# A change to a kernel

A Trainium2 kernel in raw Bass. Each change is traced through the code before it is run; then its result is given, and at the end why.

## The inputs

From the reference program:

~~~python
kernel_name = 'mk_early_fusion_d1_tok_img768_r4_7822e2'
~~~

The reference program's inputs, by name, type and shape:

~~~text
x: float32 [32, 3, 224, 224]
txt: float32 [32, 128, 192]
L0_tok_W_lin: float32 [192, 768]
L0_tok_b_lin: float32 [192]
L0_tok_cls_token: float32 [1, 192]
L0_attn_qkv_w: float32 [3, 192, 192]
L0_attn_c_proj_w: float32 [192, 192]
L0_ffn_shared_gate: float32 [192, 384]
L0_ffn_shared_up: float32 [192, 384]
L0_ffn_shared_down: float32 [384, 192]
L0_ffn_routed_gate: float32 [3, 192, 384]
L0_ffn_routed_up: float32 [3, 192, 384]
L0_ffn_routed_down: float32 [3, 384, 192]
L0_ffn_router_w: float32 [192, 3]
L0_ffn_routing_bias: float32 [3]
~~~

## The kernel

This version passes the check below. Parts that the changes do not touch are left out, as marked.

~~~python
from contextlib import ExitStack
import concourse.bass as bass
from concourse import mybir
F32 = mybir.dt.float32
F32R = mybir.dt.float32r
I32 = mybir.dt.int32
ALU = mybir.AluOpType
ACT = mybir.ActivationFunctionType
AX_X = mybir.AxisListType.X
BATCH, CHANNELS, IMAGE = 32, 3, 224
GRID = 14
PATCH = IMAGE // GRID
PATCH_DIM = CHANNELS * PATCH * PATCH
PATCHES = GRID * GRID
TXT, DIM = 128, 192
HEADS, HEAD_DIM = 12, 16
EXPERTS, INNER = 3, 384
FFNS = EXPERTS + 1
TOKENS = 1 + PATCHES + TXT
LN_EPS, RMS_EPS, ATTN_SCALE = 1e-5, 1.1920928955078125e-07, 0.12
RSQRT_MAGIC = 0x5F3759DF
RSQRT_STEPS = 11
P = 128
KT = PATCH_DIM // P
TILES = 3
PATCHES0 = PATCHES - P
REAL0 = PATCHES0 + 1
COLS0 = REAL0 + 1
COLS = COLS0 + 2 * P
TILE_AT = [0, COLS0, COLS0 + P]
TILE_COLS = [COLS0, P, P]
QK = 2 * DIM
REST = DIM - P
WIDE = DIM + REST
PAIRS = HEADS // 2
GROUP = 4
GROUPS = HEADS // GROUP
SLOT = 32
P_COLS = COLS + 3 * P
W_QKV, W_PROJ, W_FFN = 0, 3 * DIM, 4 * DIM
W_ROUTER = W_FFN + FFNS * 2 * INNER
R_COLS = EXPERTS + EXPERTS % 2
W_ALL = W_ROUTER + R_COLS
CHUNKS = INNER // P
UNITS = FFNS * CHUNKS
PE_ORDER = """
# ... lines 47 to 54 left out
ACT_ORDER = """
# ... lines 56 to 60 left out
DVE_ORDER = """
# ... lines 62 to 73 left out
def named(step):
    name = step.rstrip("0123456789")
    return (name, int(step[len(name):] or 0)) if name != "h" else (step, 0)
class Signal:
    def __init__(self, sem, per_batch):
        self.sem, self.per_batch = sem, per_batch
    def at(self, batch, count):
        return self.per_batch * batch + count
def later(batch):
    return not (isinstance(batch, int) and batch == 0)
def build(nc, xp, txt, w_tok, bias, cls, w_a, w_b, w_down, b_router, rot_cos, rot_sin,
          mask0, mask1, identity, out):
    with ExitStack() as ctx:
        def sb(name, shape, dt=F32):
            return ctx.enter_context(nc.sbuf_tensor(name, shape, dt))
        def signal(name, per_batch):
            return Signal(ctx.enter_context(nc.semaphore(name)), per_batch)
        ident = sb("ident", [P, P])
        ident_r = sb("ident_r", [P, P], F32R)
        bias_rows = sb("bias_rows", [P, DIM])
        router_bias = sb("router_bias", [P, EXPERTS])
        cos_t = sb("cos_t", [P, TILES, HEAD_DIM])
        sin_t = sb("sin_t", [P, TILES, HEAD_DIM // 2])
        causal0 = sb("causal0", [REAL0, COLS0])
        causal1 = sb("causal1", [P, P])
        w_tok_s = sb("w_tok_s", [P, KT, DIM])
        wa_hi = sb("wa_hi", [P, W_ALL], F32R)
        wa_lo = sb("wa_lo", [P, W_ALL], F32R)
        wb = sb("wb", [P, W_ALL], F32R)
        w_down_s = sb("w_down_s", [P, UNITS, DIM])
        x_s = sb("x_s", [P, KT, PATCHES])
        h0 = sb("h0", [P, TILES, DIM])
        stats = sb("stats", [P, TILES, 6])
        mean_var = sb("mean_var", [P, TILES, 2])
        rstd = sb("rstd", [P, 4, TILES])
        x_n = sb("x_n", [P, TILES, WIDE])
        xt = sb("xt", [P, 4, COLS], F32R)
# ... lines 111 to 116 left out
        v_ones = sb("v_ones", [P, TILES, HEADS, SLOT])
        residual = sb("residual", [P, TILES, DIM])
        qt = sb("qt", [P, PAIRS, COLS], F32R)
        kt = sb("kt", [P, PAIRS, COLS], F32R)
        probs = sb("probs", [P, 2 * GROUP, P_COLS])
        y_cols = sb("y_cols", [P, GROUPS, COLS])
        row_sum = sb("row_sum", [P, TILES, HEADS])
        y_rows = sb("y_rows", [P, TILES, WIDE])
        yt = sb("yt", [P, 4, COLS], F32R)
# ... lines 126 to 130 left out
        xt2 = sb("xt2", [P, 4, COLS], F32R)
# ... lines 132 to 135 left out
        ht = sb("ht", [P, 2, CHUNKS, COLS])
        o = sb("o", [P, TILES, DIM])
        ps = ctx.enter_context(nc.psum_tensor("ps", [P, 8, 512], F32))
        GATE, UP, DOWN = 5, 6, 7
        s_const = ctx.enter_context(nc.semaphore("constants_loaded"))
        RAW = 4
        s_raw = [ctx.enter_context(nc.semaphore(f"raw_weights_{j}_loaded")) for j in range(RAW)]
        s_down = ctx.enter_context(nc.semaphore("raw_down_loaded"))
        s_split = ctx.enter_context(nc.semaphore("weights_split"))
        s_clear = ctx.enter_context(nc.semaphore("buffers_cleared"))
        s_halve = ctx.enter_context(nc.semaphore("down_halved"))
        x_loaded = signal("x_loaded", 16)
        txt_loaded = signal("txt_loaded", 16)
        stored = signal("stored", 64)
        embedded = signal("embedded", 2)
        n1_turned = signal("n1_turned", 2)
        qk_done = signal("qk_done", 3)
# ... lines 153 to 186 left out
        rot_ready = signal("rot_ready", 2)
        qk_lo = signal("qk_lo", 2)
        kt_kept = signal("kt_kept", PAIRS)
        masked_a = signal("masked_a", PAIRS)
        masked_b = signal("masked_b", PAIRS)
        y_ready = signal("y_ready", 1)
        yt_lo = signal("yt_lo", 2)
# ... lines 194 to 201 left out
        chain2 = signal("chain2", 1 + 3 + RSQRT_STEPS + 8)
        def shaped(view, dims, offset=0):
            return bass.AP(view.tensor, view.offset + offset, [list(view.ap[0]), *dims])
        def f32(view):
            return view.bitcast(F32)
        def hi_lo(a, part):
            first, step = ((0, 2), (0, 3))[a] if part == 0 else ((1, 2), (1, 1))[a]
            return shaped(qk_split[a][:], [[4 * HEAD_DIM, TILES * HEADS], [step * HEAD_DIM, 2], [1, HEAD_DIM]],
                          first * HEAD_DIM)
# ... lines 211 to 215 left out
        def turns(engine, turn):
            turn(-1, True, False, False)
            turn(0, True, True, False)
            turn(1, True, True, True)
            with engine.Fori(2, BATCH - 1) as i:
                turn(i, True, True, True)
            turn(BATCH - 1, False, True, True)
            turn(BATCH, False, False, True)
        @block.sync
        def _(sp):
            sp.dma_start(w_tok_s[:], w_tok).then_inc(s_const, 16)
            sp.dma_start(x_s[:], xp[0]).then_inc(x_loaded.sem, 16)
            sp.dma_start(bias_rows[:], bias.partition_broadcast(P)).then_inc(s_const, 16)
            sp.wait_ge(s_clear, 1)
            sp.dma_start(h0[REAL0 - 1:REAL0, 0, :], cls).then_inc(s_const, 16)
            sp.dma_start(h0[:, 2, :], txt[0]).then_inc(txt_loaded.sem, 16)
            sp.dma_start(ident[:], identity).then_inc(s_const, 16)
            sp.dma_start(cos_t[:], rot_cos).then_inc(s_const, 16)
            sp.dma_start(sin_t[:], rot_sin).then_inc(s_const, 16)
            sp.dma_start(causal0[:], mask0).then_inc(s_const, 16)
            sp.dma_start(causal1[:], mask1).then_inc(s_const, 16)
            sp.dma_start(router_bias[:], b_router.partition_broadcast(P)).then_inc(s_const, 16)
            for j in range(RAW):
                if j >= 2:
                    sp.wait_ge(s_split, 4 * (j - 1))
                sp.dma_start(raw_a[j], w_a[:, j * piece:(j + 1) * piece]).then_inc(s_raw[j], 16)
                sp.dma_start(raw_b[j], w_b[:, j * piece:(j + 1) * piece]).then_inc(s_raw[j], 16)
            sp.dma_start(w_down_s[:], w_down).then_inc(s_down, 16)
            def turn(i, s1, s2, s3):
                b1, b2, b3 = i + 1, i, i - 1
                if s1 and s2:
                    sp.wait_ge(res_kept.sem, res_kept.at(b2, 1))
                    sp.wait_ge(n1_applied.sem, n1_applied.at(b2, 1))
                    sp.dma_start(h0[:, 2, :], txt[b1]).then_inc(txt_loaded.sem, 16)
                if s1 and not (isinstance(i, int) and b1 + 1 >= BATCH):
                    sp.wait_ge(embedded.sem, embedded.at(b1, 2))
                    sp.dma_start(x_s[:], xp[b1 + 1]).then_inc(x_loaded.sem, 16)
                if s3:
                    sp.wait_ge(summed.sem, summed.at(b3, 2 * FFNS))
                    sp.dma_start(out[b3, 1:REAL0, :], o[0:PATCHES0, 0, :]).then_inc(stored.sem, 16)
                    sp.dma_start(out[b3, 0:1, :], o[PATCHES0:REAL0, 0, :]).then_inc(stored.sem, 16)
                    sp.dma_start(out[b3, REAL0:REAL0 + P, :], o[:, 1, :]).then_inc(stored.sem, 16)
                    sp.dma_start(out[b3, REAL0 + P:TOKENS, :], o[:, 2, :]).then_inc(stored.sem, 16)
            turn(-1, True, False, False)
            turn(0, True, True, False)
            turn(1, True, True, True)
            with sp.Fori(2, BATCH - 2) as i:
                turn(i, True, True, True)
            turn(BATCH - 2, True, True, True)
            turn(BATCH - 1, False, True, True)
            turn(BATCH, False, False, True)
            sp.wait_ge(stored.sem, stored.at(BATCH - 1, 64))
        @block.tensor
        def _(pe):
            def mm(dst, lhs, rhs, first, last):
                return nc.tensor.matmul(dst, lhs, rhs, start=first, stop=last)
            def turned(dst, src):
                return nc.tensor.transpose(dst, src, ident[0:src.shape[0], 0:src.shape[0]])
            def tile_cols(t):
                return slice(TILE_AT[t], TILE_AT[t] + TILE_COLS[t])
            def row_cols(t):
                return slice(TILE_AT[t], TILE_AT[t] + P)
            def split_by_rows(dst, act_t, cols, w0, w1):
                w = slice(w0, w1)
                mm(dst, act_t[:, 0, cols], wa_hi[:, w], True, False)
                mm(dst, act_t[:, 0, cols], wa_lo[:, w], False, False)
                mm(dst, act_t[:, 1, cols], wa_hi[:, w], False, False)
                mm(dst, act_t[:, 2, cols], wb[:, w], False, False)
                return mm(dst, act_t[:, 3, cols], wb[:, w], False, True)
            def split_by_cols(dst, act_t, w0):
                w = slice(w0, w0 + P)
                mm(dst, wa_hi[:, w], act_t[:, 0, :], True, False)
                mm(dst, wa_hi[:, w], act_t[:, 1, :], False, False)
                mm(dst, wa_lo[:, w], act_t[:, 0, :], False, False)
                mm(dst, wb[:, w], act_t[:, 2, :], False, False)
                return mm(dst, wb[:, w], act_t[:, 3, :], False, True)
            def turn_rows(half, rows, bank, done):
                for t in range(TILES):
                    last = turned(ps[:, bank + half, tile_cols(t)], rows[0:TILE_COLS[t], t, half * P:half * P + P])
                last.then_inc(done.sem, 1)
# ... lines 296 to 312 left out
            def embed(t, b, s2):
                if t == 0:
                    pe.wait_ge(x_loaded.sem, x_loaded.at(b, 16))
                    if s2 and later(b - 1):
                        pe.wait_ge(logit_ready.sem, logit_ready.at(b - 2, 1))
                n = [PATCHES0, P][t]
                at = [0, PATCHES0][t]
                for j in range(KT):
                    last = mm(ps[0:n, 4, t * DIM:(t + 1) * DIM], x_s[:, j, at:at + n], w_tok_s[:, j, :], j == 0, j == KT - 1)
                last.then_inc(embedded.sem, 1)
            def score_a(p, b):
# ... lines 324 to 327 left out
                    pe.wait_ge(exp0_done.sem, exp0_done.at(b, p))
                for j in range(2):
                    r = slice(64 * j, 64 * j + 64)
                    last = mm(ps[0:REAL0, j, 0:COLS], kt[r, p, 0:REAL0], qt[r, p, :], True, True)
                last.then_inc(score0_done.sem, 1)
            def score_b(p, b):
                if p:
                    pe.wait_ge(exp1_done.sem, exp1_done.at(b, p))
                else:
                    pe.wait_ge(qt_kept.sem, qt_kept.at(b, PAIRS))
                    pe.wait_ge(kt_kept.sem, kt_kept.at(b, PAIRS))
                for j in range(2):
                    r = slice(64 * j, 64 * j + 64)
                    mm(ps[:, 2 + j, 0:2 * P], kt[r, p, tile_cols(1)], qt[r, p, TILE_AT[1]:COLS], True, True)
                    last = mm(ps[:, 2 + j, 2 * P:3 * P], kt[r, p, tile_cols(2)], qt[r, p, tile_cols(2)], True, True)
                last.then_inc(score1_done.sem, 1)
            def value(g, b, s1):
                if g == 0:
                    pe.wait_ge(v_kept.sem, v_kept.at(b, 2))
                    if s1:
                        pe.wait_ge(h0_ready.sem, h0_ready.at(b + 1, 2))
                    else:
                        pe.wait_ge(logit_ready.sem, logit_ready.at(b - 1, 1))
                else:
                    pe.wait_ge(y_kept.sem, y_kept.at(b, g))
                pe.wait_ge(masked_a.sem, masked_a.at(b, 2 * g + 2))
                pe.wait_ge(masked_b.sem, masked_b.at(b, 2 * g + 2))
                base = GROUP * (g % 2)
                for t in range(TILES):
                    k = REAL0 if t == 0 else P
                    at = [0, COLS, COLS + 2 * P][t]
                    for j in range(GROUP):
                        last = mm(ps[SLOT * j:SLOT * j + SLOT, 4, TILE_AT[t]:COLS], v_ones[0:k, t, GROUP * g + j, :],
                                  probs[0:k, base + j, at:at + COLS - TILE_AT[t]], t == 0, t == TILES - 1)
                last.then_inc(value_done.sem, 1)
            def y_to_rows(t, b, s1):
# ... lines 364 to 368 left out
                        pe.wait_ge(xt_hi.sem, xt_hi.at(b + 1, 2))
                        pe.wait_ge(xt_lo.sem, xt_lo.at(b + 1, 2))
                for g in range(GROUPS):
                    last = turned(ps[:, t, g * P:(g + 1) * P], y_cols[:, g, row_cols(t)])
                last.then_inc(y_turned.sem, 1)
            def project_qk(t, b, s2):
                if t == 0:
                    pe.wait_ge(xt_hi.sem, xt_hi.at(b, 2))
                    pe.wait_ge(xt_lo.sem, xt_lo.at(b, 2))
                    if s2:
                        pe.wait_ge(y_ready.sem, y_ready.at(b - 1, 1))
                split_by_rows(ps[:, t, 0:QK], xt, row_cols(t), W_QKV, W_QKV + QK).then_inc(qk_done.sem, 1)
            def project_v(b, s2):
                if s2:
                    if later(b):
                        pe.wait_ge(h1_ready.sem, h1_ready.at(b - 1, 1))
                for t in range(TILES):
                    last = split_by_rows(ps[:, 3 + t // 2, (t % 2) * DIM:(t % 2 + 1) * DIM], xt, row_cols(t),
                                         W_QKV + QK, W_QKV + 3 * DIM)
                    if t:
                        last.then_inc(v_done.sem, 1)
            def project_y(b):
                pe.wait_ge(yt_hi.sem, yt_hi.at(b, 2))
                pe.wait_ge(yt_lo.sem, yt_lo.at(b, 2))
                for t in range(TILES):
                    last = split_by_rows(ps[:, 3 + t // 2, (t % 2) * DIM:(t % 2 + 1) * DIM], yt, row_cols(t),
                                         W_PROJ, W_PROJ + DIM)
                    if t:
                        last.then_inc(proj_done.sem, 1)
            def router(b):
                pe.wait_ge(xt2_hi.sem, xt2_hi.at(b, 2))
                pe.wait_ge(xt2_lo.sem, xt2_lo.at(b, 2))
                for t in range(TILES):
                    last = split_by_rows(ps[:, 4, t * R_COLS:(t + 1) * R_COLS], xt2, row_cols(t), W_ROUTER, W_ALL)
                last.then_inc(router_done.sem, 1)
            def gate(k, b):
                if k == 0:
                    pe.wait_ge(xt2_hi.sem, xt2_hi.at(b, 2))
                    pe.wait_ge(xt2_lo.sem, xt2_lo.at(b, 2))
                if k or later(b):
                    pe.wait_ge(gate_used.sem, gate_used.at(b, k))
                w = W_FFN + (k // CHUNKS) * 2 * INNER + (k % CHUNKS) * P
                split_by_cols(ps[:, GATE, 0:COLS], xt2, w).then_inc(gate_done.sem, 1)
            def up(k, b):
                if k == 0:
                    pe.wait_ge(xt2_hi.sem, xt2_hi.at(b, 2))
                    pe.wait_ge(xt2_lo.sem, xt2_lo.at(b, 2))
                if k or later(b):
                    pe.wait_ge(h_ready.sem, h_ready.at(b, k))
                w = W_FFN + (k // CHUNKS) * 2 * INNER + (k % CHUNKS) * P + INNER
                split_by_cols(ps[:, UP, 0:COLS], xt2, w).then_inc(up_done.sem, 1)
            def down(n, b):
# ... lines 421 to 424 left out
                    pe.wait_ge(summed.sem, summed.at(b, n))
                for t in ([0, 1] if n % 2 == 0 else [2]):
                    for c in range(CHUNKS):
                        last = mm(ps[:, DOWN, (t % 2) * DIM:(t % 2 + 1) * DIM], ht[:, e % 2, c, row_cols(t)],
                                  w_down_s[:, CHUNKS * e + c, :], c == 0, c == CHUNKS - 1)
                last.then_inc(down_done.sem, 1)
            def turn(i, s1, s2, s3):
                b1, b2, b3 = i + 1, i, i - 1
                for name in PE_ORDER:
                    step, k = named(name)
                    if step == "qk_turn" and s2:
                        qk_turn(k, b2)
                    if step == "embed" and s1:
                        embed(k, b1, s2)
                    if step == "score_a" and s2:
                        score_a(k, b2)
                    if step == "score_b" and s2:
                        score_b(k, b2)
                    if step == "value" and s2:
                        value(k, b2, s1)
                    if step == "norm1_turn" and s1:
                        pe.wait_ge(n1_applied.sem, n1_applied.at(b1, 1))
                        if s2:
                            pe.wait_ge(exp0_done.sem, exp0_done.at(b2, PAIRS))
                        turn_rows(k, x_n, 0, n1_turned)
                    if step == "y_to_rows" and s2:
                        y_to_rows(k, b2, s1)
                    if step == "y_to_cols" and s2:
                        pe.wait_ge(y_ready.sem, y_ready.at(b2, 1))
                        turn_rows(k, y_rows, 3, yt_turned)
                    if step == "project_y" and s2:
                        project_y(b2)
                    if step == "project_qk" and s1:
                        project_qk(k, b1, s2)
                    if step == "project_v" and s1:
                        project_v(b1, s2)
                    if step == "router" and s2:
                        router(b2)
                    if step == "norm2_turn" and s2:
                        pe.wait_ge(n2_applied.sem, n2_applied.at(b2, 1))
                        if s1:
                            pe.wait_ge(v_kept.sem, v_kept.at(b1, 2))
                        turn_rows(k, x_n2, 3, n2_turned)
                    if step == "gate" and s3:
                        gate(k, b3)
                    if step == "up" and s3:
                        up(k, b3)
                    if step == "down" and s3:
                        down(k, b3)
# ... lines 474 to 478 left out
        def _(act):
            def copy(dst, src):
                return nc.scalar.activation(dst, src, ACT.Copy)
            def apply_norm(dst, src, coef):
                for t in range(TILES):
                    for a, z in ((0, 0), (P, REST)):
                        last = nc.scalar.activation(dst[:, t, a + z:DIM + z], src[:, t, a:DIM], ACT.Identity,
                                                    bias=coef[:, 3, t:t + 1], scale=coef[:, 0, t:t + 1])
                return last
            def turn(i, s1, s2, s3):
                b1, b2, b3 = i + 1, i, i - 1
                for name in ACT_ORDER:
                    step, k = named(name)
                    if step == "residual" and s2:
                        act.wait_ge(h0_ready.sem, h0_ready.at(b2, 2))
                        act.wait_ge(txt_loaded.sem, txt_loaded.at(b2, 16))
                        if later(b2):
                            act.wait_ge(h1_ready.sem, h1_ready.at(b2 - 1, 1))
                        copy(residual[:], h0[:]).then_inc(res_kept.sem, 1)
# ... lines 498 to 540 left out
                            act.wait_ge(value_done.sem, value_done.at(b2, 1))
                    if step == "exp_a" and s2:
                        act.wait_ge(score0_done.sem, score0_done.at(b2, k + 1))
                        nc.scalar.activation(probs[0:REAL0, slot:slot + 2, 0:COLS], ps[0:REAL0, 0:2, 0:COLS],
                                             ACT.Exp, scale=ATTN_SCALE).then_inc(exp0_done.sem, 1)
                    if step == "exp_b" and s2:
                        act.wait_ge(score1_done.sem, score1_done.at(b2, k + 1))
                        nc.scalar.activation(probs[:, slot:slot + 2, COLS:P_COLS], ps[:, 2:4, 0:3 * P],
                                             ACT.Exp, scale=ATTN_SCALE).then_inc(exp1_done.sem, 1)
                    if step == "y_keep" and s2:
                        if k == 0:
# ... lines 552 to 580 left out
        def _(pool):
            def mask_a(p, b):
                slot = (2 * p) % (2 * GROUP)
                pool.wait_ge(exp0_done.sem, exp0_done.at(b, p + 1))
                d0 = probs[0:REAL0, slot:slot + 2, 0:COLS0]
                nc.gpsimd.tensor_tensor(d0, d0, shaped(causal0[:], [[0, 2], [1, COLS0]]), ALU.mult).then_inc(masked_a.sem, 1)
            def mask_b(p, b):
                slot = (2 * p) % (2 * GROUP)
                pool.wait_ge(exp1_done.sem, exp1_done.at(b, p + 1))
                d1 = probs[:, slot:slot + 2, COLS:P_COLS]
                d1 = shaped(d1, [[P_COLS, 2], [2 * P, 2], [1, P]])
                nc.gpsimd.tensor_tensor(d1, d1, shaped(causal1[:], [[0, 2], [0, 2], [1, P]]), ALU.mult).then_inc(masked_b.sem, 1)
            def turn(i, s1, s2, s3):
                if s2:
                    for p in range(PAIRS):
                        mask_a(p, i)
                        mask_b(p, i)
            turns(pool, turn)
        @block.vector
        def _(dve):
            v = nc.vector
            steps = {chain1: 0, chain2: 0}
            def link(chain, instruction):
                steps[chain] += 1
                instruction.then_inc(chain.sem, 1)
            def chained(chain, b):
                if steps[chain] or later(b):
                    dve.wait_ge(chain.sem, chain.at(b, steps[chain]))
# ... lines 609 to 620 left out
            def norm_stats(n, chain, b, st, mv, coef):
                chained(chain, b)
                if n == 1:
                    v.tensor_copy(coef[:, 2, 0:1], st[:, 0, 0:1])
                    for t in range(TILES):
                        last = v.bn_aggr(mv[:, t, :], st[:, t, :])
                    link(chain, last)
                else:
                    link(chain, v.tensor_scalar(coef[:, 1, :], mv[:, :, 1], LN_EPS, None, ALU.add))
            def norm_newton(n, chain, b, mv, coef, ready):
                if n < RSQRT_STEPS:
                    rsqrt_step(n, chain, b, coef[:, 1, :], coef[:, 0, :], coef[:, 2, :])
                else:
                    chained(chain, b)
                    v.scalar_tensor_tensor(out=coef[:, 3, :], in0=mv[:, :, 0], scalar=-1.0, in1=coef[:, 0, :],
                                           op0=ALU.mult, op1=ALU.mult).then_inc(ready.sem, 1)
            def keep_low(h, dst, src_bank, hi_signal, b, lo_signal):
                dve.wait_ge(hi_signal.sem, hi_signal.at(b, h + 1))
                v.tensor_tensor(dst[:, 2 * h + 1, :], ps[:, src_bank + h, 0:COLS], f32(dst[:, 2 * h, :]),
                                ALU.subtract).then_inc(lo_signal.sem, 1)
            def rms_sum(n, b):
                if n == 0:
                    dve.wait_ge(squared.sem, squared.at(b, 1))
                chained(chain1, b)
                if n == 0:
                    link(chain1, v.tensor_reduce(rms[:, 1, :], squares[:], AX_X, ALU.add))
                else:
                    link(chain1, v.tensor_scalar(rms[:, 1, :], rms[:, 1, :], RMS_EPS, None, ALU.add))
# ... lines 649 to 679 left out
            def lo_part(a, b):
                dve.wait_ge(qk_hi.sem, qk_hi.at(b, a + 1))
                hi, lo = f32(hi_lo(a, 0)), hi_lo(a, 1)
                v.tensor_tensor(lo[:, :, 0], normed[a][:], hi[:, :, 0], ALU.subtract).then_inc(qk_lo.sem, 1)
            def router_bias_add(b):
                bias3 = shaped(router_bias[:], [[0, TILES], [1, EXPERTS]])
                raw_logits = shaped(ps[:, 4, 0:1], [[R_COLS, TILES], [1, EXPERTS]])
                dve.wait_ge(router_done.sem, router_done.at(b, 1))
                v.tensor_tensor(logit[:], raw_logits, bias3, ALU.add).then_inc(logit_ready.sem, 1)
# ... lines 689 to 717 left out
            def gate(k, b):
                if k or later(b):
                    dve.wait_ge(h_ready.sem, h_ready.at(b, k))
                dve.wait_ge(tanh_done.sem, tanh_done.at(b, k + 1))
                v.scalar_tensor_tensor(out=gated[:], in0=tanh_g[:], scalar=1.0, in1=ps[:, GATE, 0:COLS],
                                       op0=ALU.add, op1=ALU.mult).then_inc(gate_used.sem, 1)
            def up(k, b):
                dve.wait_ge(up_done.sem, up_done.at(b, k + 1))
                dve.wait_ge(gate_used.sem, gate_used.at(b, k + 1))
                v.tensor_tensor(ht[:, (k // CHUNKS) % 2, k % CHUNKS, :], gated[:], ps[:, UP, 0:COLS],
                                ALU.mult).then_inc(h_ready.sem, 1)
            def sum_up(n, b):
                e = n // 2
                dve.wait_ge(down_done.sem, down_done.at(b, n + 1))
                if n == 0:
                    if later(b):
                        dve.wait_ge(stored.sem, stored.at(b - 1, 64))
                tiles = [0, 1] if n % 2 == 0 else [2]
                if e:
                    dve.wait_ge(summed.sem, summed.at(b, n - 1))
# ... lines 738 to 745 left out
            def turn(i, s1, s2, s3):
                b1, b2, b3 = i + 1, i, i - 1
                steps[chain1] = steps[chain2] = 0
                for name in DVE_ORDER:
                    step, k = named(name)
                    if step == "k_keep" and s2:
                        if k == 0:
                            if later(b2):
                                dve.wait_ge(score1_done.sem, score1_done.at(b2 - 1, PAIRS))
                        dve.wait_ge(qk_turned.sem, qk_turned.at(b2, 2 * k + 2))
                        v.tensor_copy(kt[:, k, :], ps[:, (2 * k + 1) % 4, 0:COLS]).then_inc(kt_kept.sem, 1)
                    if step == "h0" and s1:
                        dve.wait_ge(embedded.sem, embedded.at(b1, 2))
                        if s2:
                            dve.wait_ge(res_kept.sem, res_kept.at(b2, 1))
                        for t, n in enumerate((PATCHES0, P)):
                            v.tensor_tensor(h0[0:n, t, :], ps[0:n, 4, t * DIM:(t + 1) * DIM], bias_rows[0:n, :],
                                            ALU.add).then_inc(h0_ready.sem, 1)
                    if step == "norm1_stats" and s1 and k:
                        norm_stats(k, chain1, b1, stats, mean_var, rstd)
                    elif step == "norm1_stats" and s1:
                        dve.wait_ge(txt_loaded.sem, txt_loaded.at(b1, 16))
                        dve.wait_ge(h0_ready.sem, h0_ready.at(b1, 2))
                        if later(b1):
                            dve.wait_ge(n1_applied.sem, n1_applied.at(b1 - 1, 1))
# ... lines 771 to 785 left out
                    if step == "y_rows" and s2:
                        dve.wait_ge(y_turned.sem, y_turned.at(b2, TILES))
                        yr = ps[:, 0:TILES, 0:QK].rearrange("p t (h s) -> p t h s", h=HEADS)
                        link(chain2, v.reciprocal(row_sum[:], yr[:, :, :, HEAD_DIM]))
                        if later(b2):
                            dve.wait_ge(yt_turned.sem, yt_turned.at(b2 - 1, 2))
                        chained(chain2, b2)
# ... lines 793 to 833 left out
                assert not s2 or steps[chain2] == chain2.per_batch, steps[chain2]
            v.memset(h0[:], 0.0).then_inc(s_clear, 1)
            v.memset(v_ones[:], 1.0)
            for j in range(RAW):
                w = slice(j * piece, (j + 1) * piece)
                dve.wait_ge(s_raw[j], 32)
                v.tensor_copy(wa_hi[:, w], raw_a[j]).then_inc(s_split, 1)
# ... lines 841 to 850 left out
def kernel(x, txt, L0_tok_W_lin, L0_tok_b_lin, L0_tok_cls_token, L0_attn_qkv_w, L0_attn_c_proj_w,
# ... lines 852 to 856 left out
    x, txt = np.asarray(x), np.asarray(txt)
    xp = x.reshape(BATCH, CHANNELS, GRID, PATCH, GRID, PATCH).transpose(0, 1, 3, 5, 2, 4)
    xp = xp.reshape(BATCH, KT, P, PATCHES).transpose(0, 2, 1, 3)
    w_tok = np.asarray(L0_tok_W_lin).T.reshape(KT, P, DIM).transpose(1, 0, 2)
    qkv = np.asarray(L0_attn_qkv_w).transpose(2, 0, 1).reshape(DIM, 3 * DIM)
    proj = np.asarray(L0_attn_c_proj_w).T
    gates = [np.asarray(L0_ffn_shared_gate), *np.asarray(L0_ffn_routed_gate)]
# ... lines 864 to 866 left out
    w_a, w_b = w[:P], np.concatenate([w[P:], w[P:]], axis=0)
    downs = np.concatenate([np.asarray(L0_ffn_shared_down)[None], np.asarray(L0_ffn_routed_down)], axis=0)
    w_down = downs.reshape(UNITS, P, DIM).transpose(1, 0, 2)
    row = np.arange(P)
    pos = np.stack([np.where(row < PATCHES0, row + 1, 0), REAL0 + row, REAL0 + P + row], axis=1).astype(np.float32)
    freqs = (np.float32(1.0 / 1024.0) ** np.linspace(0.0, 1.0, HEAD_DIM // 4, dtype=np.float32)).astype(np.float32)
    theta = pos[:, :, None] * freqs
    cos, sin = np.cos(theta).astype(np.float32), np.sin(theta).astype(np.float32)
    half_cos = np.concatenate([cos, np.ones_like(cos)], axis=2)
    rot_cos = np.concatenate([half_cos, half_cos], axis=2)
    rot_sin = np.concatenate([sin, -sin], axis=2)
    p0 = np.where(np.arange(COLS0) < PATCHES0, np.arange(COLS0) + 1, 0)
    mask0 = (p0[:REAL0, None] <= p0[None, :]).astype(np.float32)
    mask1 = np.triu(np.ones((P, P), np.float32))
    sent = {
        "xp": xp, "txt": txt, "w_tok": w_tok, "bias": np.asarray(L0_tok_b_lin).reshape(1, DIM),
        "cls": np.asarray(L0_tok_cls_token), "w_a": w_a, "w_b": w_b, "w_down": w_down,
        "b_router": np.asarray(L0_ffn_routing_bias).reshape(1, EXPERTS),
        "rot_cos": rot_cos, "rot_sin": rot_sin, "mask0": mask0, "mask1": mask1,
        "identity": np.eye(P, dtype=np.float32),
    }
    nc = bacc.Bacc("TRN2", target_bir_lowering=False, num_devices=1)
    arrays, args = {}, {}
    for name, a in sent.items():
        a = np.ascontiguousarray(a)
        arrays[f"in_{name}"] = a
        args[name] = nc.dram_tensor(f"in_{name}", a.shape, mybir.dt.from_np(a.dtype), kind="ExternalInput").ap()
    for name in ("bias", "b_router"):
        args[name] = args[name][0]
    out = nc.dram_tensor("out_0", (BATCH, TOKENS, DIM), F32, kind="ExternalOutput").ap()
# ... lines 897 to 900 left out
~~~

## The check

Each version is built for the chip and then run in the instruction-level simulator with its race detector on. The run must end, and the outputs must be finite and agree with the reference within bounds. A version can fail by a data race, a semaphore race, a deadlock, NaN or inf, wrong values, a read of memory that it has not written, or a refusal by the build. The simulator fills memory that was never written with NaN and refuses most reads of bytes that still belong to an earlier tile.

## Change 1, to the kernel above

~~~diff
--- before.py
+++ after.py
@@ -23,12 +23,14 @@
 P = 128
 KT = PATCH_DIM // P
 TILES = 3
-PATCHES0 = PATCHES - P
-REAL0 = PATCHES0 + 1
-COLS0 = REAL0 + 1
-COLS = COLS0 + 2 * P
-TILE_AT = [0, COLS0, COLS0 + P]
-TILE_COLS = [COLS0, P, P]
+SEEN = 1 + PATCHES
+SEEN1 = SEEN - P
+TXT1 = P - SEEN1
+REAL2 = TXT - TXT1
+COLS2 = REAL2 + 1
+COLS = 2 * P + COLS2
+TILE_AT = [0, P, 2 * P]
+TILE_COLS = [P, P, COLS2]
 QK = 2 * DIM
 REST = DIM - P
 WIDE = DIM + REST
@@ -36,7 +38,10 @@
 GROUP = 4
 GROUPS = HEADS // GROUP
 SLOT = 32
-P_COLS = COLS + 3 * P
+COLS1 = COLS - P
+P_LAST = COLS
+P_MID = COLS + COLS2
+P_COLS = P_MID + COLS1
 W_QKV, W_PROJ, W_FFN = 0, 3 * DIM, 4 * DIM
 W_ROUTER = W_FFN + FFNS * 2 * INNER
 R_COLS = EXPERTS + EXPERTS % 2
@@ -82,7 +87,7 @@
 def later(batch):
     return not (isinstance(batch, int) and batch == 0)
 def build(nc, xp, txt, w_tok, bias, cls, w_a, w_b, w_down, b_router, rot_cos, rot_sin,
-          mask0, mask1, identity, out):
+          mask, identity, out):
     with ExitStack() as ctx:
         def sb(name, shape, dt=F32):
             return ctx.enter_context(nc.sbuf_tensor(name, shape, dt))
@@ -90,18 +95,17 @@
             return Signal(ctx.enter_context(nc.semaphore(name)), per_batch)
         ident = sb("ident", [P, P])
         ident_r = sb("ident_r", [P, P], F32R)
-        bias_rows = sb("bias_rows", [P, DIM])
+        bias_rows = sb("bias_rows", [P, 2, DIM])
         router_bias = sb("router_bias", [P, EXPERTS])
         cos_t = sb("cos_t", [P, TILES, HEAD_DIM])
         sin_t = sb("sin_t", [P, TILES, HEAD_DIM // 2])
-        causal0 = sb("causal0", [REAL0, COLS0])
-        causal1 = sb("causal1", [P, P])
+        causal = sb("causal", [P, P])
         w_tok_s = sb("w_tok_s", [P, KT, DIM])
         wa_hi = sb("wa_hi", [P, W_ALL], F32R)
         wa_lo = sb("wa_lo", [P, W_ALL], F32R)
         wb = sb("wb", [P, W_ALL], F32R)
         w_down_s = sb("w_down_s", [P, UNITS, DIM])
-        x_s = sb("x_s", [P, KT, PATCHES])
+        x_s = sb("x_s", [P, KT, SEEN])
         h0 = sb("h0", [P, TILES, DIM])
         stats = sb("stats", [P, TILES, 6])
         mean_var = sb("mean_var", [P, TILES, 2])
@@ -117,7 +121,7 @@
         v_ones = sb("v_ones", [P, TILES, HEADS, SLOT])
         residual = sb("residual", [P, TILES, DIM])
         qt = sb("qt", [P, PAIRS, COLS], F32R)
-        kt = sb("kt", [P, PAIRS, COLS], F32R)
+        kt = sb("kt", [P, PAIRS, TILES * P], F32R)
         probs = sb("probs", [P, 2 * GROUP, P_COLS])
         y_cols = sb("y_cols", [P, GROUPS, COLS])
         row_sum = sb("row_sum", [P, TILES, HEADS])
@@ -145,8 +149,8 @@
         s_clear = ctx.enter_context(nc.semaphore("buffers_cleared"))
         s_halve = ctx.enter_context(nc.semaphore("down_halved"))
         x_loaded = signal("x_loaded", 16)
-        txt_loaded = signal("txt_loaded", 16)
-        stored = signal("stored", 64)
+        txt_loaded = signal("txt_loaded", 32)
+        stored = signal("stored", 32)
         embedded = signal("embedded", 2)
         n1_turned = signal("n1_turned", 2)
         qk_done = signal("qk_done", 3)
@@ -187,7 +191,7 @@
         rot_ready = signal("rot_ready", 2)
         qk_lo = signal("qk_lo", 2)
         kt_kept = signal("kt_kept", PAIRS)
-        masked_a = signal("masked_a", PAIRS)
+        masked_a = signal("masked_a", 2 * PAIRS)
         masked_b = signal("masked_b", PAIRS)
         y_ready = signal("y_ready", 1)
         yt_lo = signal("yt_lo", 2)
@@ -225,15 +229,16 @@
         def _(sp):
             sp.dma_start(w_tok_s[:], w_tok).then_inc(s_const, 16)
             sp.dma_start(x_s[:], xp[0]).then_inc(x_loaded.sem, 16)
-            sp.dma_start(bias_rows[:], bias.partition_broadcast(P)).then_inc(s_const, 16)
+            sp.dma_start(bias_rows[1:P, 0, :], bias.partition_broadcast(P - 1)).then_inc(s_const, 16)
+            sp.dma_start(bias_rows[0:SEEN1, 1, :], bias.partition_broadcast(SEEN1)).then_inc(s_const, 16)
+            sp.dma_start(bias_rows[0:1, 0, :], cls).then_inc(s_const, 16)
             sp.wait_ge(s_clear, 1)
-            sp.dma_start(h0[REAL0 - 1:REAL0, 0, :], cls).then_inc(s_const, 16)
-            sp.dma_start(h0[:, 2, :], txt[0]).then_inc(txt_loaded.sem, 16)
+            sp.dma_start(h0[SEEN1:P, 1, :], txt[0, 0:TXT1, :]).then_inc(txt_loaded.sem, 16)
+            sp.dma_start(h0[0:REAL2, 2, :], txt[0, TXT1:TXT, :]).then_inc(txt_loaded.sem, 16)
             sp.dma_start(ident[:], identity).then_inc(s_const, 16)
             sp.dma_start(cos_t[:], rot_cos).then_inc(s_const, 16)
             sp.dma_start(sin_t[:], rot_sin).then_inc(s_const, 16)
-            sp.dma_start(causal0[:], mask0).then_inc(s_const, 16)
-            sp.dma_start(causal1[:], mask1).then_inc(s_const, 16)
+            sp.dma_start(causal[:], mask).then_inc(s_const, 16)
             sp.dma_start(router_bias[:], b_router.partition_broadcast(P)).then_inc(s_const, 16)
             for j in range(RAW):
                 if j >= 2:
@@ -246,16 +251,15 @@
                 if s1 and s2:
                     sp.wait_ge(res_kept.sem, res_kept.at(b2, 1))
                     sp.wait_ge(n1_applied.sem, n1_applied.at(b2, 1))
-                    sp.dma_start(h0[:, 2, :], txt[b1]).then_inc(txt_loaded.sem, 16)
+                    sp.dma_start(h0[SEEN1:P, 1, :], txt[b1, 0:TXT1, :]).then_inc(txt_loaded.sem, 16)
+                    sp.dma_start(h0[0:REAL2, 2, :], txt[b1, TXT1:TXT, :]).then_inc(txt_loaded.sem, 16)
                 if s1 and not (isinstance(i, int) and b1 + 1 >= BATCH):
                     sp.wait_ge(embedded.sem, embedded.at(b1, 2))
                     sp.dma_start(x_s[:], xp[b1 + 1]).then_inc(x_loaded.sem, 16)
                 if s3:
                     sp.wait_ge(summed.sem, summed.at(b3, 2 * FFNS))
-                    sp.dma_start(out[b3, 1:REAL0, :], o[0:PATCHES0, 0, :]).then_inc(stored.sem, 16)
-                    sp.dma_start(out[b3, 0:1, :], o[PATCHES0:REAL0, 0, :]).then_inc(stored.sem, 16)
-                    sp.dma_start(out[b3, REAL0:REAL0 + P, :], o[:, 1, :]).then_inc(stored.sem, 16)
-                    sp.dma_start(out[b3, REAL0 + P:TOKENS, :], o[:, 2, :]).then_inc(stored.sem, 16)
+                    sp.dma_start(out[b3, 0:2 * P, :].rearrange("(t p) d -> p t d", p=P), o[:, 0:2, :]).then_inc(stored.sem, 16)
+                    sp.dma_start(out[b3, 2 * P:TOKENS, :], o[0:REAL2, 2, :]).then_inc(stored.sem, 16)
             turn(-1, True, False, False)
             turn(0, True, True, False)
             turn(1, True, True, True)
@@ -264,7 +268,7 @@
             turn(BATCH - 2, True, True, True)
             turn(BATCH - 1, False, True, True)
             turn(BATCH, False, False, True)
-            sp.wait_ge(stored.sem, stored.at(BATCH - 1, 64))
+            sp.wait_ge(stored.sem, stored.at(BATCH - 1, 32))
         @block.tensor
         def _(pe):
             def mm(dst, lhs, rhs, first, last):
@@ -273,10 +277,9 @@
                 return nc.tensor.transpose(dst, src, ident[0:src.shape[0], 0:src.shape[0]])
             def tile_cols(t):
                 return slice(TILE_AT[t], TILE_AT[t] + TILE_COLS[t])
-            def row_cols(t):
-                return slice(TILE_AT[t], TILE_AT[t] + P)
             def split_by_rows(dst, act_t, cols, w0, w1):
                 w = slice(w0, w1)
+                dst = dst[0:cols.stop - cols.start]
                 mm(dst, act_t[:, 0, cols], wa_hi[:, w], True, False)
                 mm(dst, act_t[:, 0, cols], wa_lo[:, w], False, False)
                 mm(dst, act_t[:, 1, cols], wa_hi[:, w], False, False)
@@ -315,8 +318,8 @@
                     pe.wait_ge(x_loaded.sem, x_loaded.at(b, 16))
                     if s2 and later(b - 1):
                         pe.wait_ge(logit_ready.sem, logit_ready.at(b - 2, 1))
-                n = [PATCHES0, P][t]
-                at = [0, PATCHES0][t]
+                n = [P, SEEN1][t]
+                at = [0, P][t]
                 for j in range(KT):
                     last = mm(ps[0:n, 4, t * DIM:(t + 1) * DIM], x_s[:, j, at:at + n], w_tok_s[:, j, :], j == 0, j == KT - 1)
                 last.then_inc(embedded.sem, 1)
@@ -328,7 +331,8 @@
                     pe.wait_ge(exp0_done.sem, exp0_done.at(b, p))
                 for j in range(2):
                     r = slice(64 * j, 64 * j + 64)
-                    last = mm(ps[0:REAL0, j, 0:COLS], kt[r, p, 0:REAL0], qt[r, p, :], True, True)
+                    mm(ps[:, j, 0:COLS], kt[r, p, 0:P], qt[r, p, :], True, True)
+                    last = mm(ps[:, j, P_LAST:P_MID], kt[r, p, 2 * P:3 * P], qt[r, p, 2 * P:COLS], True, True)
                 last.then_inc(score0_done.sem, 1)
             def score_b(p, b):
                 if p:
@@ -338,8 +342,7 @@
                     pe.wait_ge(kt_kept.sem, kt_kept.at(b, PAIRS))
                 for j in range(2):
                     r = slice(64 * j, 64 * j + 64)
-                    mm(ps[:, 2 + j, 0:2 * P], kt[r, p, tile_cols(1)], qt[r, p, TILE_AT[1]:COLS], True, True)
-                    last = mm(ps[:, 2 + j, 2 * P:3 * P], kt[r, p, tile_cols(2)], qt[r, p, tile_cols(2)], True, True)
+                    last = mm(ps[:, 2 + j, 0:COLS1], kt[r, p, P:2 * P], qt[r, p, P:COLS], True, True)
                 last.then_inc(score1_done.sem, 1)
             def value(g, b, s1):
                 if g == 0:
@@ -350,12 +353,12 @@
                         pe.wait_ge(logit_ready.sem, logit_ready.at(b - 1, 1))
                 else:
                     pe.wait_ge(y_kept.sem, y_kept.at(b, g))
-                pe.wait_ge(masked_a.sem, masked_a.at(b, 2 * g + 2))
+                pe.wait_ge(masked_a.sem, masked_a.at(b, 4 * g + 4))
                 pe.wait_ge(masked_b.sem, masked_b.at(b, 2 * g + 2))
                 base = GROUP * (g % 2)
                 for t in range(TILES):
-                    k = REAL0 if t == 0 else P
-                    at = [0, COLS, COLS + 2 * P][t]
+                    k = REAL2 if t == 2 else P
+                    at = [0, P_MID, P_LAST][t]
                     for j in range(GROUP):
                         last = mm(ps[SLOT * j:SLOT * j + SLOT, 4, TILE_AT[t]:COLS], v_ones[0:k, t, GROUP * g + j, :],
                                   probs[0:k, base + j, at:at + COLS - TILE_AT[t]], t == 0, t == TILES - 1)
@@ -369,7 +372,7 @@
                         pe.wait_ge(xt_hi.sem, xt_hi.at(b + 1, 2))
                         pe.wait_ge(xt_lo.sem, xt_lo.at(b + 1, 2))
                 for g in range(GROUPS):
-                    last = turned(ps[:, t, g * P:(g + 1) * P], y_cols[:, g, row_cols(t)])
+                    last = turned(ps[0:TILE_COLS[t], t, g * P:(g + 1) * P], y_cols[:, g, tile_cols(t)])
                 last.then_inc(y_turned.sem, 1)
             def project_qk(t, b, s2):
                 if t == 0:
@@ -377,13 +380,13 @@
                     pe.wait_ge(xt_lo.sem, xt_lo.at(b, 2))
                     if s2:
                         pe.wait_ge(y_ready.sem, y_ready.at(b - 1, 1))
-                split_by_rows(ps[:, t, 0:QK], xt, row_cols(t), W_QKV, W_QKV + QK).then_inc(qk_done.sem, 1)
+                split_by_rows(ps[:, t, 0:QK], xt, tile_cols(t), W_QKV, W_QKV + QK).then_inc(qk_done.sem, 1)
             def project_v(b, s2):
                 if s2:
                     if later(b):
                         pe.wait_ge(h1_ready.sem, h1_ready.at(b - 1, 1))
                 for t in range(TILES):
-                    last = split_by_rows(ps[:, 3 + t // 2, (t % 2) * DIM:(t % 2 + 1) * DIM], xt, row_cols(t),
+                    last = split_by_rows(ps[:, 3 + t // 2, (t % 2) * DIM:(t % 2 + 1) * DIM], xt, tile_cols(t),
                                          W_QKV + QK, W_QKV + 3 * DIM)
                     if t:
                         last.then_inc(v_done.sem, 1)
@@ -391,7 +394,7 @@
                 pe.wait_ge(yt_hi.sem, yt_hi.at(b, 2))
                 pe.wait_ge(yt_lo.sem, yt_lo.at(b, 2))
                 for t in range(TILES):
-                    last = split_by_rows(ps[:, 3 + t // 2, (t % 2) * DIM:(t % 2 + 1) * DIM], yt, row_cols(t),
+                    last = split_by_rows(ps[:, 3 + t // 2, (t % 2) * DIM:(t % 2 + 1) * DIM], yt, tile_cols(t),
                                          W_PROJ, W_PROJ + DIM)
                     if t:
                         last.then_inc(proj_done.sem, 1)
@@ -399,7 +402,7 @@
                 pe.wait_ge(xt2_hi.sem, xt2_hi.at(b, 2))
                 pe.wait_ge(xt2_lo.sem, xt2_lo.at(b, 2))
                 for t in range(TILES):
-                    last = split_by_rows(ps[:, 4, t * R_COLS:(t + 1) * R_COLS], xt2, row_cols(t), W_ROUTER, W_ALL)
+                    last = split_by_rows(ps[:, 4, t * R_COLS:(t + 1) * R_COLS], xt2, tile_cols(t), W_ROUTER, W_ALL)
                 last.then_inc(router_done.sem, 1)
             def gate(k, b):
                 if k == 0:
@@ -425,7 +428,7 @@
                     pe.wait_ge(summed.sem, summed.at(b, n))
                 for t in ([0, 1] if n % 2 == 0 else [2]):
                     for c in range(CHUNKS):
-                        last = mm(ps[:, DOWN, (t % 2) * DIM:(t % 2 + 1) * DIM], ht[:, e % 2, c, row_cols(t)],
+                        last = mm(ps[0:TILE_COLS[t], DOWN, (t % 2) * DIM:(t % 2 + 1) * DIM], ht[:, e % 2, c, tile_cols(t)],
                                   w_down_s[:, CHUNKS * e + c, :], c == 0, c == CHUNKS - 1)
                 last.then_inc(down_done.sem, 1)
             def turn(i, s1, s2, s3):
@@ -491,7 +494,7 @@
                     step, k = named(name)
                     if step == "residual" and s2:
                         act.wait_ge(h0_ready.sem, h0_ready.at(b2, 2))
-                        act.wait_ge(txt_loaded.sem, txt_loaded.at(b2, 16))
+                        act.wait_ge(txt_loaded.sem, txt_loaded.at(b2, 32))
                         if later(b2):
                             act.wait_ge(h1_ready.sem, h1_ready.at(b2 - 1, 1))
                         copy(residual[:], h0[:]).then_inc(res_kept.sem, 1)
@@ -541,11 +544,11 @@
                             act.wait_ge(value_done.sem, value_done.at(b2, 1))
                     if step == "exp_a" and s2:
                         act.wait_ge(score0_done.sem, score0_done.at(b2, k + 1))
-                        nc.scalar.activation(probs[0:REAL0, slot:slot + 2, 0:COLS], ps[0:REAL0, 0:2, 0:COLS],
+                        nc.scalar.activation(probs[:, slot:slot + 2, 0:P_MID], ps[:, 0:2, 0:P_MID],
                                              ACT.Exp, scale=ATTN_SCALE).then_inc(exp0_done.sem, 1)
                     if step == "exp_b" and s2:
                         act.wait_ge(score1_done.sem, score1_done.at(b2, k + 1))
-                        nc.scalar.activation(probs[:, slot:slot + 2, COLS:P_COLS], ps[:, 2:4, 0:3 * P],
+                        nc.scalar.activation(probs[:, slot:slot + 2, P_MID:P_COLS], ps[:, 2:4, 0:COLS1],
                                              ACT.Exp, scale=ATTN_SCALE).then_inc(exp1_done.sem, 1)
                     if step == "y_keep" and s2:
                         if k == 0:
@@ -582,14 +585,15 @@
             def mask_a(p, b):
                 slot = (2 * p) % (2 * GROUP)
                 pool.wait_ge(exp0_done.sem, exp0_done.at(b, p + 1))
-                d0 = probs[0:REAL0, slot:slot + 2, 0:COLS0]
-                nc.gpsimd.tensor_tensor(d0, d0, shaped(causal0[:], [[0, 2], [1, COLS0]]), ALU.mult).then_inc(masked_a.sem, 1)
+                d0 = probs[:, slot:slot + 2, 0:P]
+                nc.gpsimd.tensor_tensor(d0, d0, shaped(causal[:], [[0, 2], [1, P]]), ALU.mult).then_inc(masked_a.sem, 1)
+                d2 = probs[0:REAL2, slot:slot + 2, P_LAST:P_MID]
+                nc.gpsimd.tensor_tensor(d2, d2, shaped(causal[0:REAL2], [[0, 2], [1, COLS2]]), ALU.mult).then_inc(masked_a.sem, 1)
             def mask_b(p, b):
                 slot = (2 * p) % (2 * GROUP)
                 pool.wait_ge(exp1_done.sem, exp1_done.at(b, p + 1))
-                d1 = probs[:, slot:slot + 2, COLS:P_COLS]
-                d1 = shaped(d1, [[P_COLS, 2], [2 * P, 2], [1, P]])
-                nc.gpsimd.tensor_tensor(d1, d1, shaped(causal1[:], [[0, 2], [0, 2], [1, P]]), ALU.mult).then_inc(masked_b.sem, 1)
+                d1 = probs[:, slot:slot + 2, P_MID:P_MID + P]
+                nc.gpsimd.tensor_tensor(d1, d1, shaped(causal[:], [[0, 2], [1, P]]), ALU.mult).then_inc(masked_b.sem, 1)
             def turn(i, s1, s2, s3):
                 if s2:
                     for p in range(PAIRS):
@@ -731,7 +735,7 @@
                 dve.wait_ge(down_done.sem, down_done.at(b, n + 1))
                 if n == 0:
                     if later(b):
-                        dve.wait_ge(stored.sem, stored.at(b - 1, 64))
+                        dve.wait_ge(stored.sem, stored.at(b - 1, 32))
                 tiles = [0, 1] if n % 2 == 0 else [2]
                 if e:
                     dve.wait_ge(summed.sem, summed.at(b, n - 1))
@@ -753,18 +757,18 @@
                             if later(b2):
                                 dve.wait_ge(score1_done.sem, score1_done.at(b2 - 1, PAIRS))
                         dve.wait_ge(qk_turned.sem, qk_turned.at(b2, 2 * k + 2))
-                        v.tensor_copy(kt[:, k, :], ps[:, (2 * k + 1) % 4, 0:COLS]).then_inc(kt_kept.sem, 1)
+                        v.tensor_copy(kt[:, k, 0:COLS], ps[:, (2 * k + 1) % 4, 0:COLS]).then_inc(kt_kept.sem, 1)
                     if step == "h0" and s1:
                         dve.wait_ge(embedded.sem, embedded.at(b1, 2))
                         if s2:
                             dve.wait_ge(res_kept.sem, res_kept.at(b2, 1))
-                        for t, n in enumerate((PATCHES0, P)):
-                            v.tensor_tensor(h0[0:n, t, :], ps[0:n, 4, t * DIM:(t + 1) * DIM], bias_rows[0:n, :],
+                        for t, n in enumerate((P, SEEN1)):
+                            v.tensor_tensor(h0[0:n, t, :], ps[0:n, 4, t * DIM:(t + 1) * DIM], bias_rows[0:n, t, :],
                                             ALU.add).then_inc(h0_ready.sem, 1)
                     if step == "norm1_stats" and s1 and k:
                         norm_stats(k, chain1, b1, stats, mean_var, rstd)
                     elif step == "norm1_stats" and s1:
-                        dve.wait_ge(txt_loaded.sem, txt_loaded.at(b1, 16))
+                        dve.wait_ge(txt_loaded.sem, txt_loaded.at(b1, 32))
                         dve.wait_ge(h0_ready.sem, h0_ready.at(b1, 2))
                         if later(b1):
                             dve.wait_ge(n1_applied.sem, n1_applied.at(b1 - 1, 1))
@@ -786,7 +790,8 @@
                     if step == "y_rows" and s2:
                         dve.wait_ge(y_turned.sem, y_turned.at(b2, TILES))
                         yr = ps[:, 0:TILES, 0:QK].rearrange("p t (h s) -> p t h s", h=HEADS)
-                        link(chain2, v.reciprocal(row_sum[:], yr[:, :, :, HEAD_DIM]))
+                        v.reciprocal(row_sum[:, 0:2, :], yr[:, 0:2, :, HEAD_DIM])
+                        link(chain2, v.reciprocal(row_sum[0:COLS2, 2, :], yr[0:COLS2, 2, :, HEAD_DIM]))
                         if later(b2):
                             dve.wait_ge(yt_turned.sem, yt_turned.at(b2 - 1, 2))
                         chained(chain2, b2)
@@ -834,6 +839,9 @@
                 assert not s2 or steps[chain2] == chain2.per_batch, steps[chain2]
             v.memset(h0[:], 0.0).then_inc(s_clear, 1)
             v.memset(v_ones[:], 1.0)
+            v.memset(row_sum[:], 1.0)
+            v.memset(f32(kt[:]), 0.0)
+            v.memset(ps[:], 0.0)
             for j in range(RAW):
                 w = slice(j * piece, (j + 1) * piece)
                 dve.wait_ge(s_raw[j], 32)
@@ -857,6 +865,7 @@
     x, txt = np.asarray(x), np.asarray(txt)
     xp = x.reshape(BATCH, CHANNELS, GRID, PATCH, GRID, PATCH).transpose(0, 1, 3, 5, 2, 4)
     xp = xp.reshape(BATCH, KT, P, PATCHES).transpose(0, 2, 1, 3)
+    xp = np.concatenate([np.zeros((BATCH, P, KT, 1), np.float32), xp], axis=3)
     w_tok = np.asarray(L0_tok_W_lin).T.reshape(KT, P, DIM).transpose(1, 0, 2)
     qkv = np.asarray(L0_attn_qkv_w).transpose(2, 0, 1).reshape(DIM, 3 * DIM)
     proj = np.asarray(L0_attn_c_proj_w).T
@@ -867,22 +876,19 @@
     w_a, w_b = w[:P], np.concatenate([w[P:], w[P:]], axis=0)
     downs = np.concatenate([np.asarray(L0_ffn_shared_down)[None], np.asarray(L0_ffn_routed_down)], axis=0)
     w_down = downs.reshape(UNITS, P, DIM).transpose(1, 0, 2)
-    row = np.arange(P)
-    pos = np.stack([np.where(row < PATCHES0, row + 1, 0), REAL0 + row, REAL0 + P + row], axis=1).astype(np.float32)
+    pos = (np.arange(P)[:, None] + P * np.arange(TILES)[None, :]).astype(np.float32)
     freqs = (np.float32(1.0 / 1024.0) ** np.linspace(0.0, 1.0, HEAD_DIM // 4, dtype=np.float32)).astype(np.float32)
     theta = pos[:, :, None] * freqs
     cos, sin = np.cos(theta).astype(np.float32), np.sin(theta).astype(np.float32)
     half_cos = np.concatenate([cos, np.ones_like(cos)], axis=2)
     rot_cos = np.concatenate([half_cos, half_cos], axis=2)
     rot_sin = np.concatenate([sin, -sin], axis=2)
-    p0 = np.where(np.arange(COLS0) < PATCHES0, np.arange(COLS0) + 1, 0)
-    mask0 = (p0[:REAL0, None] <= p0[None, :]).astype(np.float32)
-    mask1 = np.triu(np.ones((P, P), np.float32))
+    mask = np.triu(np.ones((P, P), np.float32))
     sent = {
         "xp": xp, "txt": txt, "w_tok": w_tok, "bias": np.asarray(L0_tok_b_lin).reshape(1, DIM),
         "cls": np.asarray(L0_tok_cls_token), "w_a": w_a, "w_b": w_b, "w_down": w_down,
         "b_router": np.asarray(L0_ffn_routing_bias).reshape(1, EXPERTS),
-        "rot_cos": rot_cos, "rot_sin": rot_sin, "mask0": mask0, "mask1": mask1,
+        "rot_cos": rot_cos, "rot_sin": rot_sin, "mask": mask,
         "identity": np.eye(P, dtype=np.float32),
     }
     nc = bacc.Bacc("TRN2", target_bir_lowering=False, num_devices=1)
~~~

### Trace

1. The hunks, in order.
 - Constants: SEEN=197, SEEN1=69, TXT1=59, REAL2=69, COLS2=70, COLS=326 (unchanged), TILE_AT=[0,128,256], TILE_COLS=[128,128,70]; COLS1=198, P_LAST=326, P_MID=396, P_COLS=594 (was 710).
 - Buffers: `bias_rows` [P,2,DIM], one `causal`, `x_s` 197 wide, `kt` 384 wide. SBUF: `kt` +1392 B, `bias_rows` +768, `probs` −3712.
 - Signals: `txt_loaded` 32, `stored` 32, `masked_a` 12 per batch.
 - SP: split bias, cls, split text, one mask, two stores.
 - PE: partial rows in the last tile, new scores, value and embed shapes.
 - ACT: exp ranges. Pool: two `mask_a` instructions.
 - DVE: partial `kt` copy, h0 rows, two reciprocals, three new memsets (`row_sum`, `kt`, `ps`).
 - Host: zero column in `xp`, positions, one mask.

2. Constants semaphore. Before: w_tok, bias, cls, ident, cos, sin, causal0, causal1, router_bias = 9 DMAs, 144. After: w_tok, two bias, cls, ident, cos, sin, causal, router_bias = 9, 144. Waits for 144 in the omitted lines keep their meaning.

3. Token 0. `xp` gets a zero column first, so embed column 0 gives 0, and `bias_rows[0:1, 0, :]` holds cls. Rows 1..127 of plane 0 and 0..68 of plane 1 hold the bias; the three destinations are disjoint. Embed t=0 reads x columns 0..127, t=1 reads 128..196, n=69. The DVE writes h0 tile 0 rows 0..127 and tile 1 rows 0..68. Token order is now natural.

4. Text. `h0[SEEN1:P, 1, :]` takes 59 rows, `h0[0:REAL2, 2, :]` takes 69, total 128. Could a wait pass with one piece missing? Batch 0 waits 32, batch 1 waits 64, batch 31 waits 1024. Each equals every increment issued so far, because the next pair starts only after `res_kept` and `n1_applied` of the earlier batch. DMA increments make full multiples of 16, so both pieces have landed. Rows 69..127 of tile 1 do not meet the DVE's rows 0..68.

5. Stores. 256 rows as (t p) from tiles 0 and 1, then rows 256..324 from 69 rows: 325 = TOKENS. Two DMAs give 32; `stored.at(b - 1, 32)` is 32b and the final wait is 1024. All stores of the previous batch are required before `o` is overwritten.

6. Scores. `score_a` writes bank j columns 0..325 and 326..395, inside 512. Both matmuls start a group in one bank; the Trainium skill's PSUM page says that the flag clears bits, not data. Neither group accumulates later, so the first result stays. Moving widths are 326, 70 and 198, all even. `score_b` writes 198 columns of banks 2 and 3. `exp_a` reads 0:396 on 128 partitions, all written; `exp_b` writes probs 396..593, width 198.

7. Who writes `kt` columns 326..383, read by `kt[r, p, 2 * P:3 * P]`? `k_keep` writes only 0:326. The new `v.memset(f32(kt[:]), 0.0)` does. Stationary columns 70..127 therefore give score 0 and exp 1 in probs rows 70..127, which value skips (k=69). The memset precedes every `kt_kept` increment in the DVE's strict FIFO with waits between. It writes as fp32 into an F32R tensor; zero needs no rounding. Whether the builder objects to that writer is not shown.

8. Mask and value. Tile 0 keys: probs 0:128 times triu, key ≤ query. Tile 1: 396..523 masked. Tile 2: rows 0..68, 326..395, masked by `causal[0:REAL2]` with 70 columns; the `shaped` pattern keeps 69 partitions. Value t=0 reads probs 0..325 into columns 0..325, t=1 396..593 into 128..325, t=2 326..395 into 256..325. The first matmul covers all columns with start, the others add. Each j is its own quadrant, so a start flag does not reach another head.

9. `masked_a`: pair p leaves 2(p+1). g=0 needs pairs 0 and 1: wait 4; g=1: 8; g=2: 12. Last batch: 12·31+12=384. The two Pool instructions touch disjoint columns, so the cross-core warning does not bite. All operands are in SBUF.

10. Rows 70..127 of the last tile are no longer written by projections, router, down and y turns. Are they read? Yes, by full-partition consumers. `v.memset(ps[:], 0.0)` gives first contents. Later contents are stale but finite: bank 2 gets scores, bank 4 gets embed, value or norm turns, bank 7 gets tile 0's down product. h0 tile 2 rows 69+ stay zero, so nothing builds up between batches. The output stores only 69 rows, and `rows[0:TILE_COLS[t], t, ...]` turns only 70.

11. Could stale zeros give an inf through the reciprocal? Bank 2 rows 70+ are excluded: `row_sum[0:COLS2, 2, :]`, the rest stays 1.0 from the memset. Row 69 is the pad query; unmasked tile 0 and 1 keys give a positive sum. The first reciprocal has no increment, but the second follows it on the same engine and carries the link before `chained` waits. The router arithmetic on stale rows is partly left out.

12. Transposes: y t=2 takes [128,70] and writes ps[0:70], identity 128. Norm t=2 takes 70 rows, identity [70,70], as tile 0 did before. `dst[0:70]` matches 70 stationary columns. The `row_cols` helper is removed; every printed use is replaced; qk_turn's body is partly left out.

13. Does anything order the ps memset before PE's first write to bank 4? `embed(0, 0)` waits only for `x_loaded`. `s_clear` is incremented before the new memset, so `s_const` gives no order. A preamble wait on `s_split` or `s_halve` would, since DVE posts both after the memset. Lines 474 to 478 are left out; `project_qk` reads `wa_hi` and down reads the halved weights with no such wait printed in them, and there is room for these waits before the turns. That points towards ordering but does not prove it.

14. Does `kt` share bytes with the raw weight pieces? The definition of `raw_a` and `raw_b` is left out. If the pieces lay inside `kt`, the memset would race with SP's loads after `s_clear`. If they lie in `probs`, 8·594=4752 words still hold two double-buffered 961-column pieces for each input (3844). Nothing printed shows an alias with `kt`.

15. `kt` reuse: `k_keep` waits for `score1_done.at(b2 - 1, PAIRS)`. PE matmuls complete in program order, so score_a's new read of tile 2 is covered if it is issued before the last `score_b`. The PE order list is omitted; score_a read `kt` before as well.

16. Weighing. No printed line fails: indices, counts, masks and widths agree. The riskiest new access is the whole-PSUM memset against PE's first embed, closed only by a likely split or halve wait in the omitted preamble; next is the fp32 memset of an F32R tensor. A race is the leading alternative, a build refusal the second. The forecast is a pass.

Verdict before the run: it passes the check (chance of passing: 73 in 100).

### Result

The version passed the check. It also gave the right result on a Trainium2 chip.

## Why change 1 passed

A near version produced NaN or inf:

~~~text
NonfiniteError: row_sum has 1856 nonfinite elements, 2.517361111111111%
~~~

From that version to this one:

~~~diff
--- before.py
+++ after.py
@@ -791,5 +791,6 @@
                         dve.wait_ge(y_turned.sem, y_turned.at(b2, TILES))
                         yr = ps[:, 0:TILES, 0:QK].rearrange("p t (h s) -> p t h s", h=HEADS)
-                        link(chain2, v.reciprocal(row_sum[:], yr[:, :, :, HEAD_DIM]))
+                        v.reciprocal(row_sum[:, 0:2, :], yr[:, 0:2, :, HEAD_DIM])
+                        link(chain2, v.reciprocal(row_sum[0:COLS2, 2, :], yr[0:COLS2, 2, :, HEAD_DIM]))
                         if later(b2):
                             dve.wait_ge(yt_turned.sem, yt_turned.at(b2 - 1, 2))
@@ -839,4 +840,5 @@
             v.memset(h0[:], 0.0).then_inc(s_clear, 1)
             v.memset(v_ones[:], 1.0)
+            v.memset(row_sum[:], 1.0)
             v.memset(f32(kt[:]), 0.0)
             v.memset(ps[:], 0.0)
~~~

The last tile now holds 70 rows. `project_qk` and `y_to_rows` write only `ps[0:70]` of bank 2, so rows 70 to 127 keep zeros from `v.memset(ps[:], 0.0)` or older products. The reciprocal reads columns 16 + 32h. For heads 10 and 11 these are 336 and 368. In bank 2 the scores reach only 198 columns (`ps[:, 2 + j, 0:COLS1]`), and the turned q, whose body is partly left out, takes 326, as the turned k does in its own banks (`k_keep` copies `0:COLS`). So the words at 336 and 368 keep the memset's zero, which the count below bears out.

The near version inverted all three tiles on 128 partitions. 58 rows times 2 heads is 116 infinities; 116 of the 4608 elements of `row_sum` is the message's 2.517361111111111%. Its 1856 is 116 times 16, likely a read that repeats each value over `HEAD_DIM`.

This version inverts `yr[0:COLS2, 2, :, HEAD_DIM]` only, and `v.memset(row_sum[:], 1.0)` gives the other 58 rows a finite value for later full-partition reads. Before the change, `row_cols(t)` was always 128 wide, so every bank row was rewritten by the y turn.

The deciding rule is from the code and message: a reciprocal whose result is read later must not cover zeros left by a memset, as in the rows that the turn no longer writes with sums. Without the `row_sum` memset those rows would be unwritten memory (not run).

The trace in hindsight. The forecast was right. Step 11 decided it: "Bank 2 rows 70+ are excluded", with the rest held at 1.0. It asked about stale zeros but did not single out columns 336 and 368, where they sit. The pass settles step 7's doubt about the fp32 memset of an F32R tensor. It also settles for the check steps 13 and 14, on the `ps` memset against the first embed and the place of `raw_a` and `raw_b`; both had rested on left-out lines. Step 15 leaned on the omitted PE order, and step 11 on unseen router lines.

To carry over. When a tile is cut from 128 rows to fewer, list every full-partition reader of its PSUM bank, and check each reciprocal for zeros left by a memset in the rows and columns that nothing rewrites.
